# A change to a kernel

A Trainium2 kernel in raw Bass. Each change is traced through the code before it is run; then its result is given, and at the end why.

## The kernel

This version passes the check below. Parts that the changes do not touch are left out, as marked.

~~~python
from contextlib import ExitStack
import numpy as np
import concourse.bass as bass
from concourse import mybir
B, S, D = 16, 128, 256
HEADS, HD = 16, 16
P = 128
KT = D // P
BLK = 4
NBLK = B // BLK
TOK = B * S
N = BLK * S
GRP = 4
NG = HEADS // GRP
# ... lines 15 to 23 left out
TILES = (TOK * TOP0 + E0 * (TILE - 1)) // TILE
SHARED = UNITS - 2
BIG = 3.3895313892515355e38
def program(nc, x, ctxT, maskrow, tab_in, ident_in, aw, ab, arow, rw, rrow, fw, sort_in, sorted_x, sorted_y, out):
# ... lines 28 to 33 left out
    with ctx:
        def sb(stack, name, shape, dt):
            return stack.enter_context(nc.sbuf_tensor(name, shape, dt))
        def sem(name):
            return ctx.enter_context(nc.semaphore(name))
# ... lines 39 to 48 left out
        zero_col = sb(ctx, "zero_col", [P, 1], F32)
        rope_tab = sb(ctx, "rope_tab", [P, 2, 2, S], F32)
        zero_row = sb(ctx, "zero_row", [P, D], F32)
        first_row = sb(ctx, "first_row", [P, P], BF16)
        mask_b = sb(ctx, "mask_b", [P, B * S], BF16)
        bias_col = [sb(ctx, f"bias_col{l}", [P, 8], F32) for l in range(2)]
        bv_row = [sb(ctx, f"bv_row{l}", [P, D], F32) for l in range(2)]
        bo_row = [sb(ctx, f"bo_row{l}", [P, D], F32) for l in range(2)]
        NE, TOPS = [E0, E1], [TOP0, TOP1]
        route_w = [sb(ctx, f"route_w{l}", [P, KT, NE[l]], F32) for l in range(2)]
        route_wr = [sb(ctx, f"route_wr{l}", [P, KT, 2, NE[l]], F32R) for l in range(2)]
        route_b = [sb(ctx, f"route_b{l}", [P, NE[l]], F32) for l in range(2)]
# ... lines 61 to 70 left out
        at = ExitStack()
        ctx_raw = sb(at, "ctx_raw", [P, KT, N], F32)
        ctx_hi = sb(at, "ctx_hi", [P, KT, N], F32R)
        ctx_lo = sb(at, "ctx_lo", [P, KT, N], F32R)
        aw_hi = sb(at, "aw_hi", [P, 6, KT, D], F32R)
        aw_lo = sb(at, "aw_lo", [P, 6, KT, D], F32R)
        rope_b = sb(at, "rope_b", [P, 2, N], F32)
        qk = sb(at, "qk", [P, 2, N], F32)
        q_parts = sb(at, "q_parts", [P, 2, KT, N], F32R)
        k_parts = sb(at, "k_parts", [P, 2, KT, N], F32R)
        kexp = [sb(at, f"kexp{i}", [P, 2, NG, GRP, S], F32R) for i in range(2)]
        v32 = sb(at, "v32", [P, 2, 2, D], F32)
        v_parts = sb(at, "v_parts", [P, BLK, HEADS, VW], BF16)
        probT_hi = sb(at, "probT_hi", [P, RINGT, N], F16)
        probT_lo = sb(at, "probT_lo", [P, RINGT, N], F16)
        nmax = sb(at, "nmax", [P, 2, HEADS], F32)
        rden = sb(at, "rden", [P, 2, HEADS // 2], F32)
        o_raw = sb(at, "o_raw", [P, 2, HEADS // 2, VW], F32)
        o_sb = sb(at, "o_sb", [P, BLK, HEADS, HD], F32)
        oT_hi = sb(at, "oT_hi", [P, KT, N], F32R)
        oT_lo = sb(at, "oT_lo", [P, KT, N], F32R)
        st = ExitStack()
        prob = sb(st, "prob", [P, RING, N], F32)
        st.close()
        xn = sb(at, "xn", [P, 2, BLK, D], F32)
        aw_raw = sb(at, "aw_raw", [P, 2, KT * D], F32)
# ... lines 97 to 109 stand in the diff
        act_sb = sb(ft, "act_sb", [P, 2, N], F32)
        hid = sb(ft, "hid", [P, 2, N], F32)
        hid_hi = sb(ft, "hid_hi", [P, 2, 2, N], F32R)
        hid_lo = sb(ft, "hid_lo", [P, 2, 2, N], F32R)
        sort_c = sb(ft, "sort_c", [P, P + E0 + E0 * E0 + TILES + 1], F32)
        before_bf = sb(ft, "before_bf", [P, P], BF16)
        ones_bf = sb(ft, "ones_bf", [P, P], BF16)
        pick_bf = sb(ft, "pick_bf", [P, B + 1, E0], BF16)
        pos = sb(ft, "pos", [P, B, E0], F32)
# ... lines 119 to 123 left out
        cmp_t = sb(ft, "cmp_t", [P, TILES, E0], F32)
        of_tile = sb(ft, "of_tile", [P, TILES], F32)
        w_row = sb(ft, "w_row", [P, 2, TILES], F32)
        w_idx = sb(ft, "w_idx", [P, 2, TILES], I32)
# ... lines 128 to 133 stand in the diff
        s_vset = sem("s_vset")
        s_rope = sem("s_rope")
        s_wsplit = [sem(f"s_route_split{l}") for l in range(2)]
        def stage_sems(names, l):
            return {n: sem(f"{n}_{l}") for n in names}
        LN = {n: sem(n) for n in ("ln_stat", "ln_var", "ln_std", "ln_rstd", "ln_xn", "ln_T", "ln_hi", "ln_lo")}
        AT = [stage_sems(["aw_in0", "aw_in1", "kdma0", "kdma1", "aw_hi", "aw_lo", "ctx_in", "ctx_hi", "ctx_lo",
# ... lines 141 to 144 left out
        FF = [stage_sems(["w_in0", "w_in1", "w_hi", "w_lo", "up", "act", "hid", "hhi", "hlo", "y", "acc",
                          "route"], l) for l in range(2)]
        RT = {n: sem(n) for n in ("rlog", "rcopy", "rfun_in", "rfun")}
        TS = stage_sems(["const_in", "const", "pick", "rank", "idx", "xzero", "scatter", "w_in0", "w_in1", "w_hi", "w_lo",
                         "x_in0", "x_in1", "xT", "xhi", "xlo", "up", "act", "hid", "hhi", "hlo", "down", "ycopy",
                         "y_out0", "y_out1", "back0", "back1", "back2", "back3", "add"], "tile")
        PAIRS = TILES // 2
# ... lines 152 to 157 stand in the diff
        STEPS = 2 * NBLK
        def step_no(it, ls):
            return it * STEPS + ls
        def tile_no(it, ls, j, J):
            return it * (STEPS * J) + (ls * J + j)
# ... lines 163 to 186 stand in the diff
                        if b >= 2:
                            sp.wait_ge(a["score"], n * GROUPS + (b - 1) * NG)
                        for g2 in range(2):
                            for j in range(GRP):
                                rows = slice(64 * g2 + HD * j, 64 * g2 + HD * (j + 1))
# ... lines 192 to 198 stand in the diff
                        dst = sorted_x.rearrange("(p i r) d -> i p r d", p=P, i=2)[i]
                        sp.dma_start(dst, zero_row[:].unsqueeze(1).to_broadcast([P, TILES, D])).then_inc(TS["xzero"], 16)
                sp.wait_ge(a["kzero"], 2)
                with sp.Fori(0, NBLK - 1) as n:
                    sp.wait_ge(a["ctx_lo"], n + 1)
                    sp.dma_start(ctx_raw[:], ctxT[:, :, ds(n * N + N, N)]).then_inc(a["ctx_in"], 16)
                    keys(n)
                keys(NBLK - 1)
                sp.wait_ge(a["xadd"], 2 * NBLK)
# ... lines 208 to 249 left out
        def _(pool):
            def add_bias(m, bo, a):
                for n in range(NBLK):
                    pool.wait_ge(LN["ln_xn"], 4 * (NBLK * m + n) + 4)
                    rows = xres[:, BLK * n:BLK * (n + 1), :]
                    nc.gpsimd.tensor_tensor(rows, rows, bo[:].unsqueeze(1).to_broadcast([P, BLK, D]),
                                            ALU.add).then_inc(a["xbo"], 1)
            def split_unit(f, it, par, W):
                pool.wait_ge(f[f"w_in{par}"], it * 16 + 16)
                raw = w_raw[:, par, 0:W]
                nc.gpsimd.tensor_tensor(w_hi[par][:, 0:W], raw, zero_col[:].to_broadcast([P, W]),
                                        ALU.subtract).then_inc(f["w_hi"], 1)
                pool.wait_ge(f["w_hi"], it * 2 + par + 1)
                nc.gpsimd.tensor_tensor(w_lo[par][:, 0:W], w_raw[:, par, 0:W],
                                        w_hi[par][:, 0:W].bitcast(F32), ALU.subtract).then_inc(f["w_lo"], 1)
            def sorting():
                pool.wait_ge(TS["const_in"], 16)
                nc.gpsimd.tensor_copy(before_bf[:], sort_c[:, 0:P]).then_inc(TS["const"], 1)
# ... lines 268 to 279 stand in the diff
                    tile_weights(0, h)
                pool.wait_ge(TS["xzero"], 32)
                pool.wait_ge(LN["ln_xn"], 2 * B)
# ... lines 283 to 292 left out
                    pool.wait_ge(TS[f"y_out{q}"], 16 * ((TILES + 1 - q) // 2))
                pool.wait_ge(TS["scatter"], 16 * 2 * B)
                for b in range(B):
                    n = b // BLK
                    for r in range(2):
                        if n >= 2:
                            pool.wait_ge(TS["add"], 8 * (n - 2) + 2 * (b % BLK) + r + 1)
                        nc.gpsimd.indirect_dma_start(
                            out=xn_all[:, 8 * (n % 2) + 2 * (b % BLK) + r, :], out_offset=None, in_=sorted_y,
                            in_offset=bass.IndirectOffsetOnAxis(ap=place[:, r, b:b + 1], axis=0),
                            bounds_check=TILES * TILE - 1, oob_is_err=True).then_inc(TS[f"back{n}"], 16)
            nc.gpsimd.memset(first_row[:], 0.0).then_inc(s_set, 1)
            nc.gpsimd.memset(mask_b[:], 0.0).then_inc(s_set, 1)
            nc.gpsimd.memset(eps_col[:], EPS).then_inc(s_set, 1)
            nc.gpsimd.memset(zero_col[:], 0.0).then_inc(s_set, 1)
# ... lines 308 to 326 stand in the diff
                                            ALU.subtract).then_inc(a["ctx_lo"], 1)
                def value_parts(m):
                    for h in range(2):
                        parts = v_parts[:, 2 * h:2 * h + 2].rearrange("p b h w -> p (b h) w")
                        rest = v32[:, h].rearrange("p b (h d) -> p (b h) d", h=HEADS)
                        pool.wait_ge(a["vhi"], m * 2 + (h + 1))
                        nc.gpsimd.tensor_tensor(rest, rest, parts[:, :, 0:16], ALU.subtract).then_inc(a["vres"], 1)
                        pool.wait_ge(a["vres"], m * 2 + (h + 1))
                        nc.gpsimd.tensor_tensor(parts[:, :, 18:34], rest,
                                                zero_col[:].unsqueeze(2).to_broadcast([P, 2 * HEADS, HD]),
                                                ALU.subtract).then_inc(a["vmid"], 1)
# ... lines 338 to 345 stand in the diff
                        pool.wait_ge(a["oadd"], n * 16 + (2 * c + 1))
                        nc.gpsimd.tensor_tensor(dst, dst, raw[:, :, 34:50], ALU.add).then_inc(a["oadd"], 1)
                        pool.wait_ge(a["oadd"], n * 16 + (2 * c + 2))
                        pool.wait_ge(a["rden"], n * 8 + (c + 1))
# ... lines 350 to 361 stand in the diff
                if l == 0:
                    sorting()
                    continue
# ... lines 365 to 369 left out
        def _(act):
            def ln_act(m, xn_of=lambda n, t: xn[:, n % 2, t, :]):
                for n in range(NBLK + 1):
                    if n < NBLK:
                        act.wait_ge(LN["ln_var"], 4 * (NBLK * m + n) + 4)
                        nc.scalar.activation(std[:, n, :], meanvar[:, n, :, 1], ACT.Sqrt,
                                             bias=eps_col[:]).then_inc(LN["ln_std"], 1)
                        act.wait_ge(LN["ln_rstd"], 2 * (NBLK * m + n) + 2)
                        for t in range(BLK):
                            nc.scalar.activation(xn_of(n, t), xres[:, BLK * n + t, :], ACT.Identity,
                                                 bias=shift[:, n, t:t + 1],
                                                 scale=rstd[:, n, t:t + 1]).then_inc(LN["ln_xn"], 1)
                    for k in range(KT if n else 0):
                        act.wait_ge(LN["ln_T"], 2 * (NBLK * m + n) + k - 1)
                        nc.scalar.activation(xT_hi[:, k, N * (n - 1):N * n], bank[2 * ((n - 1) % 2) + k][:],
                                             ACT.Copy).then_inc(LN["ln_hi"], 1)
            def tile_weights_high(it, s):
                act.wait_ge(TS[f"w_in{s % 2}"], (it * 2 + (s // 2 + 1)) * 16)
                if s == 2 and isinstance(it, int) and it == 0:
# ... lines 389 to 395 stand in the diff
                    act.wait_ge(TS["up"], it * 4 + (2 * q - 2))
                nc.scalar.activation(xsT_hi[:, q].rearrange("p k t -> p (k t)"), bank[4][:], ACT.Copy).then_inc(TS["xhi"], 1)
            def tile_out(it, q):
# ... lines 399 to 401 left out
                nc.scalar.activation(y_sb[:, q].rearrange("p c d -> p (c d)"), bank[5 + q][:], ACT.Copy).then_inc(TS["ycopy"], 1)
            def tile_step(it, s, ahead, more, first):
                act.wait_ge(TS["up"], it * 4 + (s + 1))
                nc.scalar.activation(act_sb[:, s % 2, :], bank[2 * (s % 2) + 1][:], ACT.Silu).then_inc(TS["act"], 1)
                if s % 2 == 0 and more:
                    tile_rows_high(it + s // 2, 1 - s // 2)
                act.wait_ge(TS["hid"], it * 4 + (s + 1))
                if not (first and s < 2):
                    act.wait_ge(TS["down"], it * 4 + (s - 1))
# ... lines 411 to 417 stand in the diff
                    else:
                        tile_out(it, 0)
            def experts(f, J, it, first, between=None):
                for ls in range(STEPS):
                    if between and ls >= STEPS - 2:
                        between(ls - (STEPS - 2))
                    for j in range(J):
# ... lines 425 to 430 left out
                            act.wait_ge(f["y"], (step_no(it, ls) - 1) * 2)
# ... lines 432 to 445 stand in the diff
                def unit_high(m, i):
                    if l == 1:
                        act.wait_ge(a["proj"], m * 4 + (i + 1))
                        if i >= 2:
                            act.wait_ge(a["qklo"], m * 4 + (i - 1))
                        nc.scalar.activation(qk[:, i % 2, :], bank[2 * (i % 2)][:], ACT.Identity,
                                             bias=bias_col[l][:, i:i + 1],
                                             scale=0.25 if i >= 2 else 1.0).then_inc(a["qk"], 1)
                    act.wait_ge(a["qk"], m * 4 + (i + 1))
                    dst = k_parts if i < 2 else q_parts
                    nc.scalar.activation(dst[:, 0, i % 2, :], qk[:, i % 2, :], ACT.Copy).then_inc(a["qkhi"], 1)
# ... lines 457 to 480 left out
                def attend(n, build):
# ... lines 482 to 499 left out
                    for k in range(KT):
                        act.wait_ge(a["oT"], n * 2 + (k + 1))
                        nc.scalar.activation(oT_hi[:, k, :], bank[4 + k][:], ACT.Copy).then_inc(a["ohi"], 1)
                    if build:
# ... lines 504 to 512 stand in the diff
                    attend(n, True)
                attend(NBLK - 1, False)
                ln_act(2 * l + 1, (lambda n, t: xn[:, n % 2, t, :]) if l else (lambda n, t: xn_all[:, BLK * n + t, :]))
# ... lines 516 to 518 left out
                nc.scalar.activation(logit[:, :, 0:E], prods[:, :, 0, :], ACT.Copy,
                                     scale=LOGIT_SCALE if l == 0 else 1.0).then_inc(RT["rcopy"], 1)
                act.wait_ge(RT["rfun_in"], l + 1)
                nc.scalar.activation(rt[1][:, :, 0:E], rt[1][:, :, 0:E],
# ... lines 523 to 528 stand in the diff
                    with act.Fori(0, PAIRS - 2) as pair:
                        for s in range(4):
# ... lines 531 to 545 stand in the diff
                    experts(f, J, it, False)
        @block.vector
        def _(dve):
            def ln_dve(m, ready):
                def statistics(n):
                    ready(n)
                    for t in range(BLK):
                        nc.vector.bn_stats(stats[:, n % 2, t, :], xres[:, BLK * n + t, :]).then_inc(LN["ln_stat"], 1)
# ... lines 554 to 647 left out
            def sort_tokens(V, link, picked, weights):
# ... lines 649 to 678 left out
                link(V.tensor_scalar(of_tile[:], of_tile[:], float(E - 1), float(2 * P), ALU.min, ALU.mult))
                link(V.tensor_scalar(w_row[:, 0], of_tile[:], lane, None, ALU.add))
                link(V.tensor_scalar(w_row[:, 1], w_row[:, 0], float(P), None, ALU.add))
# ... lines 682 to 688 stand in the diff
                nc.vector.tensor_tensor(xsT_lo[:, q].rearrange("p k t -> p (k t)"), bank[4][:],
                                        xsT_hi[:, q].rearrange("p k t -> p (k t)").bitcast(F32),
                                        ALU.subtract).then_inc(TS["xlo"], 1)
            def tile_step(it, s, ahead, more):
                dve.wait_ge(TS["act"], it * 4 + (s + 1))
                nc.vector.tensor_tensor(hid[:, s % 2, :], bank[2 * (s % 2)][:], act_sb[:, s % 2, :],
                                        ALU.mult).then_inc(TS["hid"], 1)
                if s % 2 == 0 and more:
                    tile_rows_low(it + s // 2, 1 - s // 2)
                dve.wait_ge(TS["hhi"], it * 4 + (s + 1))
                nc.vector.tensor_tensor(hid_lo[:, s % 2, 0, :], hid[:, s % 2, :],
                                        hid_hi[:, s % 2, 0, :].bitcast(F32),
                                        ALU.subtract).then_inc(TS["hlo"], 1)
                if ahead:
                    tile_weights_low(it + s // 2, (s + 2) % 4)
            def tiles_back(n):
# ... lines 705 to 727 left out
            def experts(f, J, it, first, between=None):
                for ls in range(STEPS):
                    if between and ls >= STEPS - 2:
                        between(ls - (STEPS - 2))
                    for j in range(J):
                        t, r = tile_no(it, ls, j, J), (ls * J + j) % 2
                        dve.wait_ge(f["act"], t + 1)
                        nc.vector.tensor_tensor(hid[:, r, :], bank[2 * r][:], act_sb[:, r, :],
                                                ALU.mult).then_inc(f["hid"], 1)
# ... lines 737 to 739 left out
                        elif not first:
                            acc(f, it - 1, ls - 2 + STEPS, subs, False)
                        dve.wait_ge(f["hhi"], t + 1)
# ... lines 743 to 761 stand in the diff
                        dve.wait_ge(a["proj"], m * 4 + (i + 1))
                        if i >= 2:
                            dve.wait_ge(a["qklo"], m * 4 + (i - 1))
                        for c, dst in enumerate((qk, rope_b)):
                            nc.vector.scalar_tensor_tensor(
                                out=dst[:, r].rearrange("p (b s) -> p b s", b=BLK),
                                in0=bank[2 * r + c][:].rearrange("p (b s) -> p b s", b=BLK),
# ... lines 769 to 777 stand in the diff
                    nc.vector.tensor_tensor(dst[:, 1, r, :], qk[:, r, :], dst[:, 0, r, :].bitcast(F32),
                                            ALU.subtract).then_inc(a["qklo"], 1)
                def values(m):
                    for h in range(2):
                        dve.wait_ge(a["vps"], m * 2 + (h + 1))
                        nc.vector.tensor_tensor(v32[:, h], bank[h][:].rearrange("p (b d) -> p b d", b=2),
                                                bv_row[l][:].unsqueeze(1).to_broadcast([P, 2, D]),
                                                ALU.add).then_inc(a["v32"], 1)
# ... lines 786 to 796 left out
                def denominators(n, c):
                    dve.wait_ge(a["ocopy"], n * 8 + (c + 1))
                    nc.vector.reciprocal(rden[:, c % 2, :], o_raw[:, c % 2, :, HD]).then_inc(a["rden"], 1)
                def attend(n, build):
                    for i in range(GROUPS):
                        if i + NG < GROUPS:
                            shifted(n, i + NG)
                        elif build:
                            unit_build(n + 1, i % NG)
                        dve.wait_ge(a["phi"], n * GROUPS + (i + 1))
                        nc.vector.tensor_tensor(probT_lo[:, i % RINGT, :], bank[4 + i % 2][:],
                                                probT_hi[:, i % RINGT, :], ALU.subtract).then_inc(a["plo"], 1)
                        if i + NG >= GROUPS and build:
                            unit_low(n + 1, i % NG)
                        if i >= 5 and i % 2 == 1:
                            denominators(n, (i - 5) // 2)
                    denominators(n, 6)
                    denominators(n, 7)
                    if build:
                        values(n + 1)
                    for k in range(KT):
                        dve.wait_ge(a["ohi"], n * 2 + (k + 1))
                        nc.vector.tensor_tensor(oT_lo[:, k, :], bank[4 + k][:], oT_hi[:, k, :].bitcast(F32),
                                                ALU.subtract).then_inc(a["olo"], 1)
# ... lines 821 to 824 left out
                    for h in range(2):
                        dve.wait_ge(a["wo"], n * 2 + (h + 1))
                        rows = xres[:, ds(n * BLK + 2 * h, 2), :] if not isinstance(n, int) else \
# ... lines 828 to 837 stand in the diff
                    attend(n, True)
                attend(NBLK - 1, False)
                ln_dve(2 * l + 1, lambda n: dve.wait_ge(a["xadd"], 2 * n + 2))
                dve.wait_ge(RT["rlog"], l + 1)
                route(l, f)
                if l == 0:
# ... lines 844 to 853 left out
                    left = TILES % 2
# ... lines 855 to 866 left out
        def _(pe):
            def ln_pe(m, xn_of=lambda n, t: xn[:, n % 2, t, :], then=lambda n: None):
                for n in range(NBLK):
                    pe.wait_ge(LN["ln_xn"], 4 * (NBLK * m + n) + 4)
                    if n >= 2:
                        pe.wait_ge(LN["ln_lo"], 2 * (NBLK * m + n) - 2)
                    for k in range(KT):
                        for t in range(BLK):
                            last = nc.tensor.transpose(bank[2 * (n % 2) + k][:, P * t:P * (t + 1)],
                                                       xn_of(n, t)[:, P * k:P * (k + 1)], ident[:])
                        last.then_inc(LN["ln_T"], 1)
                    if n >= 1:
                        then(n - 1)
                then(NBLK - 1)
# ... lines 881 to 968 left out
            def tile_step(it, s, turn, ahead, first):
                if s % 2 == 0 and turn:
                    tile_turn(it + s // 2, 1 - s // 2)
                if ahead:
                    tile_up(it + (s + 1) // 4, (s + 1) % 4, first and s < 3)
                tile_down(it, s, first)
            def experts(l, f, J, it, first, final):
                for ls in range(STEPS):
                    if ls + 1 < STEPS:
                        up(l, f, J, it, ls + 1, first)
# ... lines 979 to 992 stand in the diff
                    if i == 0:
                        pe.wait_ge(a["ctx_lo"], m + 1)
                    if i >= 2:
                        pe.wait_ge(a["qk"], m * 4 + (i - 1))
                    elif not first:
                        pe.wait_ge(a["exp"], (m - 1) * GROUPS + (14 + 2 * i))
                    for c, w in enumerate(UNIT_W[l][i]):
                        def wt(part):
                            return lambda k: part[:, w, k, P * (i % 2):P * (i % 2 + 1)]
                        if i < 2:
                            right = (lambda k: ctx_hi[:, k, :], lambda k: ctx_lo[:, k, :])
                        else:
                            right = (lambda k: xT_hi[:, k, block_cols(m)], lambda k: xT_lo[:, k, block_cols(m)])
# ... lines 1006 to 1012 stand in the diff
                                        (lambda k: ctx_hi[:, k, rows], lambda k: ctx_lo[:, k, rows]),
                                        (lambda k: aw_hi[:, V_W[l], k, :], lambda k: aw_lo[:, V_W[l], k, :]))
                        if b % 2:
                            last.then_inc(a["vps"], 1)
                def scores(n, i):
                    b, g = divmod(i, NG)
                    if i == 0:
                        pe.wait_ge(a["qklo"], n * 4 + 4)
                        pe.wait_ge(a["v32"], n * 2 + 2)
# ... lines 1022 to 1061 left out
                def attend(n, build):
# ... lines 1063 to 1085 left out
                    for b in range(BLK):
                        rows = slice(P * b, P * (b + 1))
                        last = products(bank[6 + b // 2][:, D * (b % 2):D * (b % 2 + 1)],
                                        (lambda k: oT_hi[:, k, rows], lambda k: oT_lo[:, k, rows]),
# ... lines 1090 to 1098 stand in the diff
                    attend(n, True)
                attend(NBLK - 1, False)
                E = NE[l]
                def router(n):
                    pe.wait_ge(LN["ln_lo"], 2 * (NBLK * (2 * l + 1) + n + 1))
# ... lines 1104 to 1118 left out
                if l == 0:
# ... lines 1120 to 1129 left out
                    left = TILES % 2
# ... lines 1131 to 1140 left out
def kernel(**inputs):
# ... lines 1142 to 1147 left out
    def flat(w):
# ... lines 1149 to 1152 left out
    arrays["ctxT"] = tiles(a["ctx_1024"].reshape(TOK, D).T)
# ... lines 1154 to 1179 left out
    def unit(linear, gated, out):
        return np.concatenate([flat(linear), flat(gated), flat(out)], axis=1)
# ... lines 1182 to 1202 left out
~~~

## The check

Each version is built for the chip and then run in the instruction-level simulator with its race detector on. The run must end, and the outputs must be finite and agree with the reference within bounds. A version can fail by a data race, a semaphore race, a deadlock, NaN or inf, wrong values, a read of memory that it has not written, or a refusal by the build. The simulator fills memory that was never written with NaN and refuses most reads of bytes that still belong to an earlier tile.

## Change 1, to the kernel above

~~~diff
--- before.py
+++ after.py
@@ -97,13 +97,14 @@
         mask_f = xn[0:1].rearrange("p a b d -> p (a b d)")
         at.close()
         ft = ExitStack()
-        w_raw = sb(ft, "w_raw", [P, 2, 1536], F32)
+        w_raw = sb(ft, "w_raw", [P, 4, 1536], F32)
         w_hi = [sb(ft, f"w_hi{i}", [P, 1536], F32R) for i in range(2)]
-        w_lo = [sb(ft, f"w_lo{i}", [P, 1536], F32R) for i in range(2)]
         y_sb = sb(ft, "y_sb", [P, 2, 2, D], F32)
         xn_all = sb(ft, "xn_all", [P, B, D], F32)
+        w_lo = [sb(ft, f"w_lo{i}", [P, 1536], F32R) for i in range(2)]
         w_hi4 = [sb(ft, f"w_hi{i}", [P, 1536], F32R) for i in (2, 3)] + w_hi
         w_lo4 = [sb(ft, f"w_lo{i}", [P, 1536], F32R) for i in (2, 3)] + w_lo
+        w_raw4 = [w_raw[:, i, :] for i in (2, 3, 0, 1)]
         xs = sb(ft, "xs", [P, 2, 2, D], F32)
         xsT_hi = sb(ft, "xsT_hi", [P, 2, KT, TILE], F32R)
         xsT_lo = sb(ft, "xsT_lo", [P, 2, KT, TILE], F32R)
@@ -128,6 +129,7 @@
         ft.close()
         bank = [ctx.enter_context(nc.psum_tensor(f"bank{i}", [P, 512], F32)) for i in range(8)]
         s_in = sem("s_in")
+        s_first = sem("s_first")
         s_x = sem("s_x")
         s_store = sem("s_store")
         s_set = sem("s_set")
@@ -152,6 +154,8 @@
         NW = [6, 4]
         JT = [2, 1]
         V_W, O_W = [4, 2], [5, 3]
+        W_ORDER = [[2, 3, 4, 0, 1, 5], [1, 2, 0, 3]]
+        KV_WEIGHTS = [3, 2]
         UNIT_W = [[(2, 3), (2, 3), (0, 1), (0, 1)], [(1,), (1,), (0,), (0,)]]
         GROUPS = BLK * NG
         HALF = UNITS // 2
@@ -163,24 +167,36 @@
         block = ctx.enter_context(nc.Block())
         @block.sync
         def _(sp):
+            sp.dma_start(ctx_raw[:], ctxT[:, :, 0:N]).then_inc(AT[0]["ctx_in"], 16)
+            sp.dma_start(aw_raw[:, 0, :], aw[0][:, W_ORDER[0][0], :]).then_inc(AT[0]["aw_in0"], 16)
+            sp.dma_start(aw_raw[:, 1, :], aw[0][:, W_ORDER[0][1], :]).then_inc(AT[0]["aw_in1"], 16)
+            sp.dma_start(rope_tab[:], tab_in).then_inc(s_first, 16)
+            sp.dma_start(bias_col[0][:], ab[0]).then_inc(s_first, 16)
+            sp.dma_start(bv_row[0][:], arow[0][0:1, :].to_broadcast([P, D])).then_inc(s_first, 16)
             sp.dma_start(xres[:], x.rearrange("b s d -> s b d")).then_inc(s_x, 16)
             sp.dma_start(ident[:], ident_in).then_inc(s_in, 16)
-            sp.dma_start(rope_tab[:], tab_in).then_inc(s_in, 16)
             sp.dma_start(mask_f, maskrow).then_inc(s_in, 16)
-            for l in range(2):
-                sp.dma_start(bias_col[l][:], ab[l]).then_inc(s_in, 16)
-                sp.dma_start(bv_row[l][:], arow[l][0:1, :].to_broadcast([P, D])).then_inc(s_in, 16)
-                sp.dma_start(bo_row[l][:], arow[l][1:2, :].to_broadcast([P, D])).then_inc(s_in, 16)
-                sp.dma_start(route_w[l][:], rw[l]).then_inc(s_in, 16)
-                sp.dma_start(route_b[l][:], rrow[l].to_broadcast([P, NE[l]])).then_inc(s_in, 16)
+            def later_constants():
+                sp.dma_start(bo_row[0][:], arow[0][1:2, :].to_broadcast([P, D])).then_inc(s_in, 16)
+                sp.dma_start(bias_col[1][:], ab[1]).then_inc(s_in, 16)
+                sp.dma_start(bv_row[1][:], arow[1][0:1, :].to_broadcast([P, D])).then_inc(s_in, 16)
+                sp.dma_start(bo_row[1][:], arow[1][1:2, :].to_broadcast([P, D])).then_inc(s_in, 16)
+                for l in range(2):
+                    sp.dma_start(route_w[l][:], rw[l]).then_inc(s_in, 16)
+                    sp.dma_start(route_b[l][:], rrow[l].to_broadcast([P, NE[l]])).then_inc(s_in, 16)
             for l in range(2):
                 a, f, J = AT[l], FF[l], JT[l]
                 if l > 0:
                     sp.wait_ge(TS["ycopy"], TILES)
-                for w in range(NW[l]):
-                    if w >= 2:
-                        sp.wait_ge(a["aw_lo"], w - 1)
-                    sp.dma_start(aw_raw[:, w % 2, :], aw[l][:, w, :]).then_inc(a[f"aw_in{w % 2}"], 16)
+                    sp.dma_start(ctx_raw[:], ctxT[:, :, 0:N]).then_inc(a["ctx_in"], 16)
+                for i, w in enumerate(W_ORDER[l]):
+                    if l == 0 and i < 2:
+                        continue
+                    if i >= 2:
+                        sp.wait_ge(a["aw_lo"], i - 1)
+                    sp.dma_start(aw_raw[:, i % 2, :], aw[l][:, w, :]).then_inc(a[f"aw_in{i % 2}"], 16)
+                if l == 0:
+                    later_constants()
                 def keys(n):
                     sp.wait_ge(a["qklo"], n * 4 + 2)
                     for b in range(BLK):
@@ -192,7 +208,6 @@
                                 src = k_parts[rows, :, :, b * S:(b + 1) * S]
                                 dst = kexp[b % 2][rows, :, g2::2, j, :]
                                 sp.dma_start(dst.bitcast(F32), src.bitcast(F32)).then_inc(a[f"kdma{b % 2}"], 16)
-                sp.dma_start(ctx_raw[:], ctxT[:, :, 0:N]).then_inc(a["ctx_in"], 16)
                 if l == 0:
                     sp.wait_ge(s_set, 6)
                     for i in range(2):
@@ -268,12 +283,14 @@
                 nc.gpsimd.memset(ones_bf[:], 1.0).then_inc(TS["const"], 1)
                 pool.wait_ge(TS["idx"], 1)
                 def tile_weights(j, h):
-                    if j == 0:
+                    if j == 1:
                         pool.wait_ge(FF[0]["w_lo"], 2)
-                    else:
-                        pool.wait_ge(TS["w_lo"], 2 * j + h - 1)
+                    elif j > 1:
+                        pool.wait_ge(TS["w_lo"], 2 * j + h - 3)
+                    if j:
+                        pool.wait_ge(TS["w_hi"], 2 * j + h - 1)
                     nc.gpsimd.indirect_dma_start(
-                        out=w_raw[:, h, :], out_offset=None, in_=fw[0].rearrange("u p c -> (u p) c"),
+                        out=w_raw4[2 * (j % 2) + h], out_offset=None, in_=fw[0].rearrange("u p c -> (u p) c"),
                         in_offset=bass.IndirectOffsetOnAxis(ap=w_idx[:, h, j:j + 1], axis=0),
                         bounds_check=2 * E0 * P - 1, oob_is_err=True).then_inc(TS[f"w_in{h}"], 16)
                 for h in range(2):
@@ -308,19 +325,14 @@
             pool.wait_ge(s_set, 4)
             nc.gpsimd.memset(first_row[0:1, :], 1.0).then_inc(s_set, 1)
             nc.gpsimd.memset(zero_row[:], 0.0).then_inc(s_set, 1)
-            pool.wait_ge(s_in, 16 * 13)
-            for l in range(2):
+            def split_routers():
+              for l in range(2):
                 nc.gpsimd.tensor_copy(route_wr[l][:, :, 0, :], route_w[l][:]).then_inc(s_wsplit[l], 1)
                 pool.wait_ge(s_wsplit[l], 1)
                 nc.gpsimd.tensor_tensor(route_wr[l][:, :, 1, :], route_w[l][:],
                                         route_wr[l][:, :, 0, :].bitcast(F32), ALU.subtract).then_inc(s_wsplit[l], 1)
             for l in range(2):
                 a, f = AT[l], FF[l]
-                if l == 0:
-                    for i in range(2):
-                        nc.gpsimd.memset(kexp[i][:].bitcast(F32), 0.0).then_inc(a["kzero"], 1)
-                nc.gpsimd.memset(v_parts[:, :, :, HD:HD + 2], 1.0).then_inc(a["vones"], 1)
-                add_bias(2 * l, bo_row[l], a)
                 def context_low(m):
                     pool.wait_ge(a["ctx_hi"], m + 1)
                     nc.gpsimd.tensor_tensor(ctx_lo[:], ctx_raw[:], ctx_hi[:].bitcast(F32),
@@ -338,8 +350,14 @@
                         pool.wait_ge(a["vmid"], m * 2 + (h + 1))
                         nc.gpsimd.tensor_tensor(parts[:, :, 34:50], rest, parts[:, :, 18:34],
                                                 ALU.subtract).then_inc(a["vlo"], 1)
-                def outputs(n):
+                def rotate(m, i):
+                    pool.wait_ge(s_rope, m * 8 + 2 * (i + 1))
+                    nc.gpsimd.tensor_tensor(qk[:, i % 2, :], qk[:, i % 2, :], rope_b[:, i % 2, :], ALU.add).then_inc(a["qk"], 1)
+                def outputs(n, build):
                     for c in range(2 * BLK):
+                        if build and l == 0:
+                            for i in {4: (0,), 5: (1, 2), 6: (3,)}.get(c, ()):
+                                rotate(n + 1, i)
                         raw, dst = o_raw[:, c % 2], o_sb[:, c // 2, 8 * (c % 2):8 * (c % 2) + 8, :]
                         pool.wait_ge(a["ocopy"], n * 8 + (c + 1))
                         nc.gpsimd.tensor_tensor(dst, raw[:, :, 0:16], raw[:, :, 18:34], ALU.add).then_inc(a["oadd"], 1)
@@ -350,12 +368,25 @@
                         nc.gpsimd.tensor_tensor(dst, dst, rden[:, c % 2].unsqueeze(2).to_broadcast([P, 8, HD]),
                                                 ALU.mult).then_inc(a["o"], 1)
                 context_low(0)
+                if l == 0:
+                    rotate(0, 0)
+                    rotate(0, 1)
+                nc.gpsimd.memset(v_parts[:, :, :, HD:HD + 2], 1.0).then_inc(a["vones"], 1)
                 value_parts(0)
+                if l == 0:
+                    for i in range(2):
+                        nc.gpsimd.memset(kexp[i][:].bitcast(F32), 0.0).then_inc(a["kzero"], 1)
+                    pool.wait_ge(s_in, 16 * 10)
+                    split_routers()
+                add_bias(2 * l, bo_row[l], a)
+                if l == 0:
+                    rotate(0, 2)
+                    rotate(0, 3)
                 with pool.Fori(0, NBLK - 1) as n:
                     context_low(n + 1)
-                    outputs(n)
+                    outputs(n, True)
                     value_parts(n + 1)
-                outputs(NBLK - 1)
+                outputs(NBLK - 1, False)
                 pool.wait_ge(a["xadd"], 2 * NBLK)
                 for par in range(2):
                     split_unit(f, 0, par, 768 * JT[l])
@@ -389,7 +420,7 @@
                     act.wait_ge(FF[0]["y"], STEPS * 2)
                 elif not (isinstance(it, int) and it == 0):
                     act.wait_ge(TS["down"], it * 4 + s - 3)
-                nc.scalar.activation(w_hi4[s][:], w_raw[:, s % 2, :], ACT.Copy).then_inc(TS["w_hi"], 1)
+                nc.scalar.activation(w_hi4[s][:], w_raw4[s], ACT.Copy).then_inc(TS["w_hi"], 1)
             def tile_rows_high(it, q):
                 act.wait_ge(TS["xT"], it * 2 + (q + 1))
                 if not (isinstance(it, int) and it == 0):
@@ -411,7 +442,7 @@
                 nc.scalar.activation(hid_hi[:, s % 2, 0, :], hid[:, s % 2, :],
                                      ACT.Copy).then_inc(TS["hhi"], 1)
                 if ahead:
-                    tile_weights_high(it + s // 2, (s + 2) % 4)
+                    tile_weights_high(it + (s + 3) // 4, (s + 3) % 4)
                 if s % 2 == 0 and not (first and s == 0):
                     if s == 0:
                         tile_out(it - 1, 1)
@@ -432,14 +463,13 @@
                         nc.scalar.activation(hid_hi[:, ls % 2, j, :], hid[:, (ls * J + j) % 2, :],
                                              ACT.Copy).then_inc(f["hhi"], 1)
             act.wait_ge(s_set, 5)
-            act.wait_ge(s_vset, 2)
             for l in range(2):
                 a, f, J = AT[l], FF[l], JT[l]
-                for w in range(NW[l]):
-                    act.wait_ge(a[f"aw_in{w % 2}"], 16 * (w // 2 + 1))
-                    nc.scalar.activation(aw_hi[:, w].rearrange("p k d -> p (k d)"), aw_raw[:, w % 2, :],
-                                         ACT.Copy).then_inc(a["aw_hi"], 1)
-                ln_act(2 * l)
+                def weights_high(steps):
+                    for i in steps:
+                        act.wait_ge(a[f"aw_in{i % 2}"], 16 * (i // 2 + 1))
+                        nc.scalar.activation(aw_hi[:, W_ORDER[l][i]].rearrange("p k d -> p (k d)"), aw_raw[:, i % 2, :],
+                                             ACT.Copy).then_inc(a["aw_hi"], 1)
                 def context_high(m):
                     act.wait_ge(a["ctx_in"], m * 16 + 16)
                     nc.scalar.activation(ctx_hi[:], ctx_raw[:], ACT.Copy).then_inc(a["ctx_hi"], 1)
@@ -504,9 +534,21 @@
                         for g in range(NG):
                             exps(n + 1, g)
                 context_high(0)
-                for i in range(4):
-                    unit_high(0, i)
+                weights_high(range(KV_WEIGHTS[l]))
+                unit_high(0, 0)
+                unit_high(0, 1)
                 values_high(0)
+                weights_high(range(KV_WEIGHTS[l], NW[l]))
+                if l == 1:
+                    for i in range(2):
+                        flat = kexp[i][:].rearrange("p c g h t -> p (c g h t)")
+                        nc.scalar.activation(flat, zero_col[:].to_broadcast([P, 2 * NG * GRP * S]),
+                                             ACT.Copy).then_inc(AT[1]["kzero"], 1)
+                ln_act(2 * l)
+                if l == 1:
+                    act.wait_ge(s_vset, 2)
+                unit_high(0, 2)
+                unit_high(0, 3)
                 for g in range(NG):
                     exps(0, g)
                 with act.Fori(0, NBLK - 1) as n:
@@ -523,6 +565,7 @@
                                      ACT.Exp if l == 0 else ACT.Sigmoid).then_inc(RT["rfun"], 1)
                 if l == 0:
                     experts(f, J, 0, True, lambda s: tile_weights_high(0, s))
+                    tile_weights_high(0, 2)
                     tile_rows_high(0, 0)
                     for s in range(4):
                         tile_step(0, s, True, True, True)
@@ -531,15 +574,11 @@
                             tile_step(pair + 1, s, True, True, False)
                     left = TILES % 2
                     for s in range(4):
-                        tile_step(PAIRS - 1, s, s < 2 or left, s == 0 or left, False)
+                        tile_step(PAIRS - 1, s, s < 1 + 2 * left, s == 0 or left, False)
                     if left:
                         for s in range(2):
                             tile_step(PAIRS, s, False, False, False)
                     tile_out(*divmod(TILES - 1, 2))
-                    for i in range(2):
-                        flat = kexp[i][:].rearrange("p c g h t -> p (c g h t)")
-                        nc.scalar.activation(flat, zero_col[:].to_broadcast([P, 2 * NG * GRP * S]),
-                                             ACT.Copy).then_inc(AT[1]["kzero"], 1)
                     continue
                 experts(f, J, 0, True)
                 with act.Fori(1, HALF) as it:
@@ -682,7 +721,7 @@
                 V.tensor_copy(w_idx[:], w_row[:]).then_inc(TS["idx"], 1)
             def tile_weights_low(it, s):
                 dve.wait_ge(TS["w_hi"], it * 4 + (s + 1))
-                nc.vector.tensor_tensor(w_lo4[s][:], w_raw[:, s % 2, :], w_hi4[s][:].bitcast(F32),
+                nc.vector.tensor_tensor(w_lo4[s][:], w_raw4[s], w_hi4[s][:].bitcast(F32),
                                         ALU.subtract).then_inc(TS["w_lo"], 1)
             def tile_rows_low(it, q):
                 dve.wait_ge(TS["xhi"], it * 2 + (q + 1))
@@ -743,19 +782,20 @@
                         nc.vector.tensor_tensor(hid_lo[:, ls % 2, j, :], hid[:, r, :],
                                                 hid_hi[:, ls % 2, j, :].bitcast(F32),
                                                 ALU.subtract).then_inc(f["hlo"], 1)
-            dve.wait_ge(s_in, 16 * 13)
-            dve.wait_ge(s_set, 4)
-            nc.vector.tensor_scalar(mask_b[0:1, :], mask_f, 1.0, -BIG, ALU.not_equal, ALU.mult).then_inc(s_vset, 1)
-            nc.vector.tensor_scalar(bias_col[1][:, 2:4], bias_col[1][:, 2:4], 0.25, None, ALU.mult).then_inc(s_vset, 1)
-            dve.wait_ge(s_x, 16)
+            def first_constants():
+                dve.wait_ge(s_in, 16 * 10)
+                dve.wait_ge(s_set, 4)
+                nc.vector.tensor_scalar(mask_b[0:1, :], mask_f, 1.0, -BIG, ALU.not_equal, ALU.mult).then_inc(s_vset, 1)
+                nc.vector.tensor_scalar(bias_col[1][:, 2:4], bias_col[1][:, 2:4], 0.25, None, ALU.mult).then_inc(s_vset, 1)
             for l in range(2):
                 a, f, J = AT[l], FF[l], JT[l]
-                for w in range(NW[l]):
-                    dve.wait_ge(a["aw_hi"], w + 1)
-                    nc.vector.tensor_tensor(aw_lo[:, w].rearrange("p k d -> p (k d)"), aw_raw[:, w % 2, :],
-                                            aw_hi[:, w].rearrange("p k d -> p (k d)").bitcast(F32),
-                                            ALU.subtract).then_inc(a["aw_lo"], 1)
-                ln_dve(2 * l, tiles_back if l else lambda n: None)
+                def weights_low(steps):
+                    for i in steps:
+                        w = W_ORDER[l][i]
+                        dve.wait_ge(a["aw_hi"], i + 1)
+                        nc.vector.tensor_tensor(aw_lo[:, w].rearrange("p k d -> p (k d)"), aw_raw[:, i % 2, :],
+                                                aw_hi[:, w].rearrange("p k d -> p (k d)").bitcast(F32),
+                                                ALU.subtract).then_inc(a["aw_lo"], 1)
                 def unit_build(m, i):
                     r = i % 2
                     if l == 0:
@@ -769,9 +809,6 @@
                                 scalar=bias_col[l][:, 4 * c + i:4 * c + i + 1],
                                 in1=rope_tab[:, i // 2, c].unsqueeze(1).to_broadcast([P, BLK, S]),
                                 op0=ALU.add, op1=ALU.mult).then_inc(s_rope, 1)
-                        dve.wait_ge(s_rope, m * 8 + 2 * (i + 1))
-                        nc.vector.tensor_tensor(qk[:, r, :], qk[:, r, :], rope_b[:, r, :],
-                                                ALU.add).then_inc(a["qk"], 1)
                 def unit_low(m, i):
                     r, dst = i % 2, k_parts if i < 2 else q_parts
                     dve.wait_ge(a["qkhi"], m * 4 + (i + 1))
@@ -828,10 +865,21 @@
                             xres[:, n * BLK + 2 * h:n * BLK + 2 * h + 2, :]
                         nc.vector.tensor_tensor(rows, bank[6 + h][:].rearrange("p (b d) -> p b d", b=2), rows,
                                                 ALU.add).then_inc(a["xadd"], 1)
-                for i in range(4):
+                weights_low(range(KV_WEIGHTS[l]))
+                if l == 0:
+                    dve.wait_ge(s_first, 16 * 3)
+                for i in range(2):
                     unit_build(0, i)
                     unit_low(0, i)
                 values(0)
+                weights_low(range(KV_WEIGHTS[l], NW[l]))
+                if l == 0:
+                    first_constants()
+                    dve.wait_ge(s_x, 16)
+                ln_dve(2 * l, tiles_back if l else lambda n: None)
+                for i in range(2, 4):
+                    unit_build(0, i)
+                    unit_low(0, i)
                 for g in range(NG):
                     shifted(0, g)
                 with dve.Fori(0, NBLK - 1) as n:
@@ -979,14 +1027,8 @@
                     elif not final:
                         up(l, f, J, it + 1, 0, False)
                     down(f, J, it, ls, first)
-            pe.wait_ge(s_in, 16 * 13)
             for l in range(2):
                 a, f, J = AT[l], FF[l], JT[l]
-                ln_pe(2 * l)
-                pe.wait_ge(LN["ln_lo"], 2 * NBLK * (2 * l + 1))
-                pe.wait_ge(a["aw_lo"], NW[l])
-                pe.wait_ge(s_vset, 2)
-                pe.wait_ge(s_set, 5)
                 def block_cols(n):
                     return slice(n * N, n * N + N) if isinstance(n, int) else ds(n * N, N)
                 def unit(m, i, first):
@@ -1006,7 +1048,10 @@
                         last = products(bank[2 * (i % 2) + c][:], (wt(aw_hi), wt(aw_lo)), right)
                     last.then_inc(a["proj"], 1)
                 def values(m):
-                    pe.wait_ge(a["qk"], m * 4 + 3)
+                    if isinstance(m, int) and m == 0:
+                        pe.wait_ge(a["qk"], 1)
+                    else:
+                        pe.wait_ge(a["qk"], m * 4 + 3)
                     for b in range(BLK):
                         rows = slice(P * b, P * (b + 1))
                         last = products(bank[b // 2][:, D * (b % 2):D * (b % 2 + 1)],
@@ -1090,9 +1135,20 @@
                                         (lambda k: aw_hi[:, O_W[l], k, :], lambda k: aw_lo[:, O_W[l], k, :]))
                         if b % 2:
                             last.then_inc(a["wo"], 1)
-                for i in range(4):
-                    unit(0, i, True)
+                pe.wait_ge(a["aw_lo"], KV_WEIGHTS[l])
+                unit(0, 0, True)
+                unit(0, 1, True)
                 values(0)
+                pe.wait_ge(a["v32"], 2)
+                pe.wait_ge(a["qk"], 2)
+                pe.wait_ge(s_in, 16 * 10)
+                ln_pe(2 * l)
+                pe.wait_ge(LN["ln_lo"], 2 * NBLK * (2 * l + 1))
+                pe.wait_ge(a["aw_lo"], NW[l])
+                pe.wait_ge(s_vset, 2)
+                pe.wait_ge(s_set, 5)
+                unit(0, 2, True)
+                unit(0, 3, True)
                 for g in range(NG):
                     scores(0, g)
                 with pe.Fori(0, NBLK - 1) as n:
~~~

### Trace

**Step 1. Hunks in order.**
- SBUF: `w_raw` goes from 2 to 4 slots of 6 KiB; `w_lo` moves behind `xn_all`; `w_raw4` is a list of views in slot order 2, 3, 0, 1.
- Semaphores and tables: `s_first`, `W_ORDER`, `KV_WEIGHTS` are new.
- SP: first loads are reordered; rope_tab, bias_col[0] and bv_row[0] count on `s_first`; the other constants count on `s_in`; weights follow `W_ORDER`; the ctx_raw load moves ahead of the weights.
- Pool sorting: `tile_weights` gets new waits on `TS["w_lo"]`, `TS["w_hi"]` and targets `w_raw4[2*(j%2)+h]`.
- Pool layer: `split_routers`, memsets and `add_bias` move; `rotate` is new (the rope add moves from DVE to Pool) and runs inside `outputs`.
- ACT: `tile_weights_high` runs at offset s+3; `weights_high` in two parts; key units and values precede `ln_act`; kexp zeroing moves into layer 1.
- DVE: `first_constants`, `weights_low` in two parts, the rope add is removed, key units and values precede `ln_dve`.
- PE: units 0, 1 and values precede `ln_pe`; waits move.

**Step 2. Space and overlay.** From the start of `ft`, w_raw is 0-24 KiB, w_hi 24-36, y_sb 36-40, xn_all 40-56, w_lo 56-68, the added w_hi pair 68-80 and the added w_lo pair 80-92. In `at`, ctx_raw, ctx_hi and ctx_lo take 0-12, aw_hi 12-24, aw_lo 24-36, rope_b 36-40, qk 40-44, q_parts 44-52, k_parts 52-60. The printed part of `ft` with 12 KiB more is about 130 KiB. The persistent tensors are partly left out, so the full total cannot be formed. Nothing printed shows it above the roughly 208 KiB that the Trainium skill's SBUF page calls usable.

**Step 3. Are the load counts right?** `s_first` gets 3 loads, and DVE waits `16 * 3`. `s_in` gets ident and mask (2), four in `later_constants`, then 2 per layer (4): 10 in all. The waits are `16 * 10` on Pool, DVE and PE. These agree, and each asks for the full sum, so no partial count can satisfy one.

**Step 4. Layer-0 prologue: can SP reach `later_constants`?** Step i=5 waits `aw_lo >= 4`, so DVE must pass `values(0)` and low-split i=3. DVE needs unit_low(0,0): `qkhi >= 1`, from ACT, from `qk >= 1`, from Pool `rotate(0, 0)`, which waits `s_rope >= 2`. DVE's two `scalar_tensor_tensor` in unit_build(0,0) give 2. Pool reaches that rotate after `context_low(0)`, which needs only ctx_hi. rotate(0,1) needs s_rope 4, from unit_build(0,1). Pool's `wait_ge(s_in, 16 * 10)` stands after value_parts(0), so nothing circular appears. SP arrives.

**Step 5. Does losing `act.wait_ge(s_vset, 2)` in layer 0 let `ln_act` overwrite mask_f in xn?** ACT writes xn only after `ln_var` and `ln_rstd`, both raised by DVE after `first_constants`, which reads mask_f earlier in the same in-order queue. The PSUM banks of the early values are released by `wait_ge(a["v32"], 2)` and those of the units by `wait_ge(a["qk"], 2)`. Those waits close it.

**Step 6. The new operand.** `rotate` on Pool adds qk and rope_b, both fp32 SBUF tensors of [P, 512]. GpSimd may read those; PSUM is not involved. Legal.

**Step 7. First loop trip, layer 0, n=0: does rotate inside `outputs` keep pace with DVE?** DVE `attend(0, True)` runs i=0..15. At i=12..15 it calls `unit_build(1, i % NG)`, then the probT_lo subtract, then `unit_low(1, i % NG)`. Only after these does it reach `if i >= 5 and i % 2 == 1: denominators(n, (i - 5) // 2)`.

The values of rden are therefore 1 after i=5, 2 after i=7, 3 after i=9, 4 after i=11, and 5 at the end of i=13.

Pool `outputs(0, True)`: every body c waits `pool.wait_ge(a["rden"], n * 8 + (c + 1))`. Bodies c=0..3 need rden 1..4, available after i=11. At the head of c=4, Pool does rotate(1, 0), waiting `s_rope >= 8 + 2 = 10`. The prologue left 8 and unit_build(1,0) at i=12 gives 10. Then qk is 5, ACT raises qkhi to 5, and unit_low(1,0) at i=12 passes.

Now i=13. unit_build(1,1) raises s_rope to 12. unit_low(1,1) waits `qkhi >= 1*4 + 2 = 6`. ACT raises it only after `act.wait_ge(a["qk"], 6)`. The sixth qk increment is Pool's rotate(1, 1), placed at the head of c=5 by `{4: (0,), 5: (1, 2), 6: (3,)}`. Before it Pool must finish body c=4, which waits rden >= 5. That fifth increment is `denominators(0, 4)`, at the end of DVE's i=13, behind unit_low(1,1).

The ring is DVE at qkhi 6, ACT at qk 6, Pool at rden 5, and back to DVE. DVE is an in-order queue, so the reciprocal cannot pass the blocked subtract. No other printed line raises qk in layer 0: the DVE add with `.then_inc(a["qk"], 1)` was removed by this diff, and ACT's version is under `if l == 1`. In the earlier code DVE made the add itself in unit_build, without needing Pool.

**Step 8. Could unit (1,1) be satisfied by an older count?** The prologue raises qkhi by 4 and unit (1,0) makes 5. Six is not reached. The ring holds on every schedule.

**Step 9. Layer 1 start.** Pool `sorting()` issues the back gathers, and at n=2 waits `TS["add"] >= 1`. That count appears to come from `tiles_back`, called in `ln_dve(2, tiles_back)`; its lines are left out. DVE now runs unit_low(0,0) before that, waiting for qkhi, for proj, for PE's `ctx_lo >= 1`, for Pool's `context_low(0)`, which stands after sorting. This looks like a second ring. The early units would also write qk (40-44) and k_parts (52-60) over xn_all (40-56), while tiles_back has yet to read it. Both lie behind step 7.

**Step 10. Tile weights.** For j=1 the transfer goes to w_raw4 slots 2 and 3, that is w_raw slots 0 and 1, after `FF[0]["w_lo"] >= 2`, and after `TS["w_hi"] >= 1 + h`. These too come later than the stall, and they hold nothing that would come first.

**Step 11. Weighing.** The prologue counts agree and its waits resolve, so layer 0 should enter the first attend loop. There the ring of step 7 is certain: DVE waits for Pool's second rotation, and Pool waits for DVE's fifth reciprocal. The layer-1 ring and overlay are later. The forecast is a hang in layer 0, first loop trip, at i=13.

Verdict before the run: it deadlocks (chance of passing: 3 in 100).

### Result

The version deadlocked.

~~~text
DeadlockException: Deadlock detected!
simulate(): machine quiescent with 32 timeline(s) still parked — deadlock:
  core 0 I-101: parked on SemWait { wait: SyncWait { sync_type: semaphore, id: 129, ant_name: Some("qklo_0"), wait_mode: sem_ge_reg, wait_value: None, wait_reg: Some("SP_tmp_98") }, receive_overhead_ns: 0 }
  core 0 I-1610: parked on SemWait { wait: SyncWait { sync_type: semaphore, id: 127, ant_name: Some("qk_0"), wait_mode: sem_ge_reg, wait_value: None, wait_reg: Some("Activation_tmp_1607") }, receive_overhead_ns: 8 }
  core 0 I-3019: parked on SemWait { wait: SyncWait { sync_type: semaphore, id: 128, ant_name: Some("qkhi_0"), wait_mode: sem_ge_reg, wait_value: None, wait_reg: Some("DVE_tmp_3011") }, receive_overhead_ns: 7 }
  core 0 I-517: parked on SemWait { wait: SyncWait { sync_type: semaphore, id: 148, ant_name: Some("rden_0"), wait_mode: sem_ge_reg, wait_value: None, wait_reg: Some("Pool_tmp_505") }, receive_overhead_ns: 35 }
  core 0 I-5503: parked on SemWait { wait: SyncWait { sync_type: semaphore, id: 127, ant_name: Some("qk_0"), wait_mode: sem_ge_reg, wait_value: None, wait_reg: Some("PE_tmp_5500") }, receive_overhead_ns: 29 }
[cut]
~~~

## Trying a fix

Step 7 found it: I-3019 is DVE at qkhi_0, I-1610 ACT at qk_0, I-517 Pool at rden_0; the message is cut after I-5503. Both of each body's rotations must precede its rden wait. Step 9's layer-1 ring and overlay need the normalization before the key units.

~~~diff
--- before.py
+++ after.py
@@ -357,5 +357,5 @@
                     for c in range(2 * BLK):
                         if build and l == 0:
-                            for i in {4: (0,), 5: (1, 2), 6: (3,)}.get(c, ()):
+                            for i in {4: (0, 1), 5: (2, 3)}.get(c, ()):
                                 rotate(n + 1, i)
                         raw, dst = o_raw[:, c % 2], o_sb[:, c // 2, 8 * (c % 2):8 * (c % 2) + 8, :]
@@ -536,14 +536,19 @@
                 context_high(0)
                 weights_high(range(KV_WEIGHTS[l]))
+                def normalize():
+                    weights_high(range(KV_WEIGHTS[l], NW[l]))
+                    if l == 1:
+                        for i in range(2):
+                            flat = kexp[i][:].rearrange("p c g h t -> p (c g h t)")
+                            nc.scalar.activation(flat, zero_col[:].to_broadcast([P, 2 * NG * GRP * S]),
+                                                 ACT.Copy).then_inc(AT[1]["kzero"], 1)
+                    ln_act(2 * l)
+                if l == 1:
+                    normalize()
                 unit_high(0, 0)
                 unit_high(0, 1)
                 values_high(0)
-                weights_high(range(KV_WEIGHTS[l], NW[l]))
-                if l == 1:
-                    for i in range(2):
-                        flat = kexp[i][:].rearrange("p c g h t -> p (c g h t)")
-                        nc.scalar.activation(flat, zero_col[:].to_broadcast([P, 2 * NG * GRP * S]),
-                                             ACT.Copy).then_inc(AT[1]["kzero"], 1)
-                ln_act(2 * l)
+                if l == 0:
+                    normalize()
                 if l == 1:
                     act.wait_ge(s_vset, 2)
@@ -869,13 +874,16 @@
                 if l == 0:
                     dve.wait_ge(s_first, 16 * 3)
+                else:
+                    weights_low(range(KV_WEIGHTS[l], NW[l]))
+                    ln_dve(2 * l, tiles_back)
                 for i in range(2):
                     unit_build(0, i)
                     unit_low(0, i)
                 values(0)
-                weights_low(range(KV_WEIGHTS[l], NW[l]))
-                if l == 0:
+                if l == 0:
+                    weights_low(range(KV_WEIGHTS[l], NW[l]))
                     first_constants()
                     dve.wait_ge(s_x, 16)
-                ln_dve(2 * l, tiles_back if l else lambda n: None)
+                    ln_dve(2 * l, lambda n: None)
                 for i in range(2, 4):
                     unit_build(0, i)
@@ -1136,4 +1144,7 @@
                         if b % 2:
                             last.then_inc(a["wo"], 1)
+                if l == 1:
+                    ln_pe(2 * l)
+                    pe.wait_ge(LN["ln_lo"], 2 * NBLK * (2 * l + 1))
                 pe.wait_ge(a["aw_lo"], KV_WEIGHTS[l])
                 unit(0, 0, True)
@@ -1142,6 +1153,7 @@
                 pe.wait_ge(a["v32"], 2)
                 pe.wait_ge(a["qk"], 2)
-                pe.wait_ge(s_in, 16 * 10)
-                ln_pe(2 * l)
+                if l == 0:
+                    pe.wait_ge(s_in, 16 * 10)
+                    ln_pe(2 * l)
                 pe.wait_ge(LN["ln_lo"], 2 * NBLK * (2 * l + 1))
                 pe.wait_ge(a["aw_lo"], NW[l])
~~~

Body 4 now follows rotations 0 and 1, body 5 rotations 2 and 3, so each rden wait has its producer free. In layer 1 tiles_back precedes every key unit, which frees Pool's gathers and xn_all. All totals stay the same. The remaining risk is the 12 KiB shift of the sorting tensors: a left-out one, likely place, might now lie under xn or aw_raw while gathers still read it. Chance of passing: 66 in 100.

The patched version passed the check.

The run confirms that the patched version completes with right values; it was not run on a chip. The patch cures the ring of step 7. It gives up the layer-1 part of the reordering: the key units and values again follow `ln_act`, `ln_dve` and `ln_pe`. That half rests on the left-out `tiles_back` lines, and no run tested it alone. The forecast's concern about `place` was likewise a guess at left-out lines.

## Why change 1 failed

The deciding rule comes from the code: no wait may need an increment that stands behind it, directly or through other engines, in the same in-order stream. Before the change DVE made the rope add itself in `unit_build`, so no `qk` increment stood in Pool's `outputs`.

The Trainium skill's tensor-engine page calls the Scalar, Vector and GpSimd queues strict FIFO, so none of the three engines in the ring can pass its blocked instruction, and a chip would hang too (not run).

The trace in hindsight. The forecast of a hang was right, by the true cause. Step 7 decided it, and steps 7 and 8 hold on recount.

Step 9 rested on the left-out `tiles_back` lines. Its layer-1 ring and overlay lie behind the stall, so the failing run shows neither. The patched version removes both together with the first ring, so its pass does not show that either would have failed alone. Step 5 assumed left-out `ln_var` lines, step 2 left-out sizes. The first result settles that the changed version builds and deadlocks, and the printed code places the stall in layer 0; the left-out lines it does not settle.

To carry over. When an operation in a cross-engine chain moves to another engine, list what that engine must finish before reaching it, and check that none of it needs, directly or through other engines, an increment that stands behind the waiting engine's own wait, at every loop index where the two interleave.
